# Hypergraph layer: more single-pass chunks in its first block, later LayerNorm steps there, and a reworked buffer order for the first incidence chunks

A Trainium2 kernel in raw Bass, reviewed for correctness before it was run.

## The reference

~~~python
import numpy as np
import jax
import jax.numpy as jnp
def _softmax(x, axis=-1):
    return jax.nn.softmax(x, axis=axis)
def _gelu(x):
    return jax.nn.gelu(x, approximate=True)
def _silu(x):
    return jax.nn.silu(x)
def _sigmoid(x):
    return jax.nn.sigmoid(x)
def _layernorm(x, axis=-1, eps=1e-05):
    m = jnp.mean(x, axis=axis, keepdims=True)
    v = jnp.var(x, axis=axis, keepdims=True)
    return (x - m) / jnp.sqrt(v + eps)
def _scatter_add(tgt, idx, src, axis=0):
    return tgt.at[idx].add(src)
def _segment_sum(src, seg, n):
    return jax.ops.segment_sum(src, seg, n)
kernel_name = 'mk_adj_preln_d2_adj_r2_7ed9c2'
def setup_inputs(seed: int=0):
    np.random.seed(seed)
    _w = jnp.asarray
    def _rec_inputs():
        import jax
        import jax.numpy as jnp
        _gk = jax.random.key(seed)
        x = 7.22e-05 + 1 * jax.random.normal(jax.random.fold_in(_gk, 1), (4096, 256), jnp.float32)
        _a = jax.random.bernoulli(jax.random.fold_in(_gk, 2), 0.000488281, (4096, 4096))
        _a = jnp.logical_or(_a, jnp.eye(4096, dtype=bool))
        _af = _a.astype(jnp.float32)
        _af = _af * jax.random.uniform(jax.random.fold_in(_gk, 3), (4096, 4096), jnp.float32, 0.05, 1)
        adj = _af
        return (x, adj)
    x, adj = _rec_inputs()
    def _L0_gnn_setup():
        import jax, jax.numpy as jnp
        import numpy as np
        N, NFEAT, NHID = (8192, 256, 256)
        def _gc_layer(x, adj, W):
            support = adj @ x
            h = jnp.concatenate([x, support], axis=1)
            return h @ W
        key = jax.random.key(seed)
        k1, k2, k3, k4 = jax.random.split(key, 4)
        x = jax.random.normal(k1, (N, NFEAT), dtype=jnp.float32)
        adj = jax.random.uniform(k2, (N, N), dtype=jnp.float32)
        stdv1 = 1.0 / np.sqrt(NHID)
        W1 = jax.random.uniform(k3, (2 * NFEAT, NHID), dtype=jnp.float32, minval=-stdv1, maxval=stdv1)
        W2 = jax.random.uniform(k4, (2 * NHID, NHID), dtype=jnp.float32, minval=-stdv1, maxval=stdv1)
        return {'x': x, 'adj': adj, 'W1': W1, 'W2': W2}
    _L0_gnn_all = _L0_gnn_setup()
    _L0_gnn_in = {k: v for k, v in _L0_gnn_all.items() if k in ('W1', 'W2')}
    del _L0_gnn_all
    def _L1_gnn_setup():
        import jax, jax.numpy as jnp
        import numpy as np
        N = 4096
        D = 256
        EPS = 1e-12
        key = jax.random.key(seed)
        k1, k2 = jax.random.split(key)
        cur = jax.random.normal(k1, (N, D), dtype=jnp.float32)
        incidence_m = jax.random.normal(k2, (N, N), dtype=jnp.float32)
        return {'cur': cur, 'incidence_m': incidence_m}
    _L1_gnn_all = _L1_gnn_setup()
    _L1_gnn_in = {k: v for k, v in _L1_gnn_all.items() if k in ()}
    del _L1_gnn_all
    return {'x': x, 'adj': adj, 'L0_gnn_W1': _L0_gnn_in['W1'], 'L0_gnn_W2': _L0_gnn_in['W2']}
def reference(x, adj, L0_gnn_W1, L0_gnn_W2):
    import jax
    import jax.numpy as jnp
    def _L0_gnn_ref(x, adj, W1, W2):
        import jax, jax.numpy as jnp
        import numpy as np
        N, NFEAT, NHID = (8192, 256, 256)
        def _gc_layer(x, adj, W):
            support = adj @ x
            h = jnp.concatenate([x, support], axis=1)
            return h @ W
        h = jax.nn.relu(_gc_layer(x, adj, W1))
        h = jax.nn.relu(_gc_layer(h, adj, W2))
        return h
    def _L1_gnn_ref(cur, incidence_m):
        import jax, jax.numpy as jnp
        import numpy as np
        N = 4096
        D = 256
        EPS = 1e-12
        mask = incidence_m > 0
        head = jax.lax.stop_gradient(mask.astype(incidence_m.dtype))
        head = head / jnp.maximum(jnp.sqrt(jnp.sum(head * head, axis=-1, keepdims=True)), EPS)
        inc = incidence_m + head
        edge_fea = inc @ cur
        edge_degree = jnp.sum(inc, axis=-1, keepdims=True)
        return edge_fea / edge_degree
    h = jnp.maximum(_layernorm(x, axis=-1), 0.0)
    x = x + _L0_gnn_ref(h, adj, L0_gnn_W1, L0_gnn_W2)
    h = jnp.maximum(_layernorm(x, axis=-1), 0.0)
    x = x + _L1_gnn_ref(h, adj)
    return x
_drawn_inputs = setup_inputs
def setup_inputs(seed=0):
    import zlib
    import numpy as np
    out = dict(_drawn_inputs(seed))
    spreads = {}
    factors = {}
    for name, (base, spread) in spreads.items():
        noise = np.random.default_rng([zlib.crc32(name.encode()), seed]).standard_normal(out[name].shape)
        drawn = base * np.exp(spread * noise) if base else spread * noise
        out[name] = jnp.asarray(drawn.astype(out[name].dtype))
    for name, factor in factors.items():
        out[name] = (out[name] * factor).astype(out[name].dtype)
    return out
~~~

## The kernel before

This version passed the check below.

Parts that the change does not touch are left out, as marked.

~~~python
import concourse.bass as bass
from concourse import mybir
from contextlib import ExitStack
P = 128
N = 4096
D = 256
K = D // P
BW = 512
NB = N // BW
IT = BW // P
CT = 2
CW = CT * BW
NC = N // (P * CT)
RING, RING_MORE = 4, 4
HI_RING = 4
LO_RING, LO_MORE = 2, 2
LN_EPS = 1e-5
NORM_EPS = 1e-12
GRAPH_1, GRAPH_2, HYPER = range(3)
WA_1, WB, WA_2 = range(3)
HI, LO = range(2)
WHOLE = range(1, NC, 2)
WHOLE_FIRST = range(NC // 2 - 1, NC - 2, 2)
TAKE = 1
MAKE = 3
SPLIT_MADE, SPLIT_MADE_HI = 5, 7
STATS, ROOT, RSTD = 5, 7, 7
NORM, SPLIT_NORM = 9, 9
WA_AT = (4, 9)
FOLD = 2
COUNT, COUNT_TAKE = 10, 14
FINISH = 9
LN_STEPS = 6
LN_HEAD = NB // 2
def gnn_kernel(nc, adj_t, x_rows, x_cols, w, out, h_mem, g_mem, x1_mem, rn_mem, rd_mem):
    f32, f32r = mybir.dt.float32, mybir.dt.float32r
    ALU, ACT = mybir.AluOpType, mybir.ActivationFunctionType
    with ExitStack() as ctx:
        def sb(name, shape, dt=f32, where=ctx):
            return where.enter_context(nc.sbuf_tensor(name, shape, dt))
        def sem(name):
            return ctx.enter_context(nc.semaphore(name))
        with ExitStack() as graph_only:
            g_lo_1 = sb("g_lo1", [P, N // P, D], f32r, graph_only)
        raw_more = sb("raw_more", [P, RING_MORE, CW])
        lo_more = sb("lo_more", [P, LO_MORE, CW], f32r)
        step_more = sb("step_more", [P, CW])
        rd_row = sb("rd_row", [P, CW])
        g_lo = [sb("g_lo0", [P, N // P, D], f32r), g_lo_1]
        with ExitStack() as head_only:
            x_all = sb("x_all", [P, NB, IT, D], f32, head_only)
        with ExitStack() as graph_only:
            g_hi_1 = sb("g_hi1", [P, N // P, D], f32r, graph_only)
        g_whole = sb("g_whole", [P, N // P, D])
        g_hi = [sb("g_hi0", [P, N // P, D], f32r), g_hi_1]
        raw = sb("raw", [P, RING, CW])
        hi = sb("hi", [P, HI_RING, CW], f32r)
        lo = sb("lo", [P, LO_RING, CW], f32r)
        w_hi = sb("w_hi", [P, 3, K, D], f32r)
        w_lo = sb("w_lo", [P, 3, K, D], f32r)
        xblk = sb("xblk", [P, K, BW])
        nat = sb("nat", [P, IT, D])
        acc = sb("acc", [P, CW])
        ident = sb("ident", [P, P])
        ones = sb("ones", [P, 2])
        ones_r = sb("ones_r", [P, 2], f32r)
        stats = sb("stats", [P, 2 * IT, 6])
        mv = sb("mv", [P, 2 * IT, 2])
        nmean2 = sb("nmean2", [P, 2 * IT])
        var = sb("var", [P, 2 * IT])
        root = sb("root", [P, 2 * IT])
        quot = sb("quot", [P, 2 * IT])
        rstd = sb("rstd", [P, 2 * IT])
        shift = sb("shift", [P, 2 * IT])
        cnt = sb("cnt", [P, N // P])
        rsum = sb("rsum", [P, N // P])
        col_a = sb("col_a", [P, N // P])
        col_b = sb("col_b", [P, N // P])
# ... lines 79 to 89 left out
        main = ctx.enter_context(nc.psum_tensor("main", [P, 2, K, BW], f32))
        turned = ctx.enter_context(nc.psum_tensor("turned", [P, K, BW], f32))
        made = ctx.enter_context(nc.psum_tensor("made", [P, IT, D], f32))
        turned_of = [turned[:, :, :], main[:, 0, :, :]]
        made_of = [made[:, :, :], main[:, 1, :, :].rearrange("p k (t d) -> p (k t) d", d=D)]
        raw_full = [sem(f"raw_full{r}") for r in range(RING + RING_MORE)]
        inc_ready = sem("inc_ready")
        hi_ready = sem("hi_ready")
        lo_ready = sem("lo_ready")
# ... lines 99 to 143 left out
        def blocks(eng, one):
            for layer in (GRAPH_1, GRAPH_2, HYPER):
                for b in range(2):
                    one(NB * layer + b, layer, b, b)
# ... lines 148 to 151 left out
        def is_first(q):
            return isinstance(q, int) and q == 0
        def is_at(q, number):
            return isinstance(q, int) and q == number
        def before(q, layer, b):
            if isinstance(b, int) and b == 0:
                return layer - 1, NB - 1
            return layer, b - 1
        def tiles(b):
            return bass.ds(b * IT, IT)
        W_ORDER = [(1, WB), (0, WA_1), (2, WA_2), (3, WB)]
        w_raw = [xblk[:, n, :].rearrange("p (k d) -> p k d", k=K) for n in range(2)]
        w_raw += [nat[:, 2 * n:2 * n + 2, :] for n in range(2)]
        def whole(q, layer, c):
            return layer == HYPER and c in (WHOLE_FIRST if is_at(q, 2 * NB) else WHOLE)
        def split_list(q, layer):
            return [c for c in range(NC) if not whole(q, layer, c)]
        def splits(q, layer, c):
            here = sum(not whole(q, layer, a) for a in range(c))
            if layer != HYPER or is_at(q, 2 * NB):
                return q * NC + here
            return (q - (2 * NB + 1)) * (NC - len(WHOLE)) + (2 * NB + 1) * NC - len(WHOLE_FIRST) + here
        def chunk_before(q, layer, c, back):
            if c >= back:
                return q, layer, c - back
            return q - 1, before(q, layer, b_of(q, layer))[0], c - back + NC
        def b_of(q, layer):
            return q - NB * layer
        def ring_of(layer):
            return RING + RING_MORE if layer == HYPER else RING
        def raw_at(layer, c):
            r = c % ring_of(layer)
            return raw[:, r, :] if r < RING else raw_more[:, r - RING, :]
        def wait_raw(eng, q, layer, c):
            ring = ring_of(layer)
            loads = 16 * (c // ring + 1)
            if layer != HYPER:
                eng.wait_ge(raw_full[c % ring], q * (16 * NC // ring) + loads)
            else:
                if c % ring < RING:
                    loads += 2 * NB * (16 * NC // RING)
                eng.wait_ge(raw_full[c % ring], (q - 2 * NB) * (16 * NC // ring) + loads)
        def lo_ring(layer):
            return LO_RING + LO_MORE if layer == HYPER else LO_RING
        def lo_at(q, layer, c):
            r = slot(q, layer, c, lo_ring(layer))
            return lo[:, r, :] if r < LO_RING else lo_more[:, r - LO_RING, :]
        def lo_free(q, layer, c):
            n = split_list(q, layer).index(c)
            if is_at(q, 2 * NB) and n < LO_RING:
                return last_of_slot(q, layer, c, LO_RING)
            if is_at(q, 2 * NB) and n < LO_RING + LO_MORE:
                return q * NC
            return last_of_slot(q, layer, c, lo_ring(layer))
        def last_of_slot(q, layer, c, ring):
            n = split_list(q, layer).index(c) - ring
            if n >= 0:
                return q * NC + (split_list(q, layer)[n] + 1)
            was = before(q, layer, b_of(q, layer))[0]
            return (q - 1) * NC + (split_list(q - 1, was)[n] + 1)
        def slot(q, layer, c, ring):
            return split_list(q, layer).index(c) % ring
        @block.sync
        def _(sp):
            def load_chunk(layer, b, c):
                sp.dma_start(raw_at(layer, c), adj_t[b, c, :, :]).then_inc(raw_full[c % ring_of(layer)], 16)
            for i in range(LN_HEAD):
                sp.dma_start(x_all[:, 2 * i:2 * i + 2, :, :], x_rows[2 * i:2 * i + 2, :, :, :].rearrange(
                    "b p t d -> p b t d")).then_inc(x_loaded[i], 16)
            for c in range(RING):
                load_chunk(GRAPH_1, 0, c)
            for b in range(NB):
# ... lines 224 to 229 left out
            def one(q, layer, b, half):
                for c in range(NC):
                    if is_first(q) and c < RING:
                        continue
                    new = is_at(q, 2 * NB) and RING <= c < RING + RING_MORE
                    back = RING if is_at(q, 2 * NB) and c < RING else ring_of(layer)
                    old_q, old_layer, old_c = chunk_before(q, layer, c, back)
                    if new:
                        sp.wait_ge(chunk_done, q * NC)
                    elif whole(old_q, old_layer, old_c):
                        sp.wait_ge(chunk_done, old_q * NC + (old_c + 1))
                    else:
                        sp.wait_ge(hi_ready, splits(old_q, old_layer, old_c + 1))
                        sp.wait_ge(lo_ready, splits(old_q, old_layer, old_c + 1))
                    load_chunk(layer, b, c)
            blocks(sp, one)
        @block.gpsimd
        def _(pool):
# ... lines 248 to 254 left out
            def load_h(q, layer, b, k):
                if not (is_first(q) and k == 0):
                    pool.wait_ge(h_used, q * K + k)
                pool.dma_start(h_old[:, :, :].bitcast(f32), h_mem[layer, b, k, :, :, :]).then_inc(h_loaded, 16)
# ... lines 259 to 266 left out
            def load_x_cols(b):
                if not is_at(b, 0):
                    pool.wait_ge(made_done, b + 2 * NB)
                load_xblk(x_cols[b, :, :])
# ... lines 271 to 333 left out
            def last(b, half, more):
                load_xblk(x1_mem[b, :, :])
                spread(rd_row[:, 0:BW], rd_mem, b, rd_loaded)
                if more:
                    pool.wait_ge(inc_ready, b * NC + NC)
                    spread(rn_row[:, half, :], rn_mem, b + 2, rn_loaded[half])
                pool.wait_ge(xblk_ready, b + (NB + 1))
# ... lines 341 to 350 left out
        def _(act):
# ... lines 352 to 357 left out
                act.wait_ge(var_ready, n)
                nc.scalar.activation(root[:, 0:width], var[:, 0:width], ACT.Sqrt).then_inc(root_ready, 1)
            def g_hi_from(source, dest, b):
                nc.scalar.activation(dest[:, tiles(b), :], source, ACT.Copy).then_inc(g_hi_ready, 1)
            def head_norm(i):
                ln_root(i + 1, 2 * IT)
                act.wait_ge(rstd_ready, i + 1)
                for b in range(2):
                    for t in range(IT):
                        n = b * IT + t
                        ins = nc.scalar.activation(x_all[:, 2 * i + b, t, :], x_all[:, 2 * i + b, t, :], ACT.Relu,
                                                   bias=shift[:, n:n + 1], scale=rstd[:, n:n + 1])
                    ins.then_inc(normed, 1)
            def head_h(b):
                act.wait_ge(turned_done, b + 1)
                if b >= 2:
                    act.wait_ge(head_stored[b % 2], 32 * (b // 2))
                    act.wait_ge(made_done, b - 1)
                nc.scalar.activation(hi[:, b % 2, :], turned_of[b % 2], ACT.Copy).then_inc(h_hi_ready, 1)
            def head_g(b):
                act.wait_ge(made_done, b + 1)
                g_hi_from(made_of[b % 2], g_hi[0], b)
            act.wait_ge(const_step, 2)
            nc.scalar.activation(ones_r[:, :], ones[:, :], ACT.Copy).then_inc(ones_ready, 1)
            split_w(0)
            head_norm(0)
            split_w(1)
            split_w(2)
            for i in range(LN_HEAD):
                head_h(2 * i)
                head_h(2 * i + 1)
                if i + 1 < LN_HEAD:
                    head_norm(i + 1)
                head_g(2 * i)
                head_g(2 * i + 1)
            split_w(3)
            for half in range(2):
                act.wait_ge(head_stored[half], 32 * NB // 2)
            def after_graph_1(c, q, b, half):
                if c == TAKE:
                    act.wait_ge(chunk_done, q * NC)
                    if not is_at(q, 1):
                        act.wait_ge(h_stored, (q - 1) * 16)
                        act.wait_ge(made_done, q + (NB - 1))
                    nc.scalar.activation(h_new[:, HI, :, :], main[:, half, :, :], ACT.Relu).then_inc(h_hi_ready, 1)
                if c == SPLIT_MADE_HI:
                    act.wait_ge(made_done, q + NB)
                    g_hi_from(made[:, :, :], g_hi[1], b)
            def after_graph_2(c, q, b, half):
                if c == ROOT:
                    ln_root(q - NB + LN_HEAD, IT)
                if c == NORM:
                    act.wait_ge(rstd_ready, q - NB + LN_HEAD)
                    if is_at(q, NB + 1):
                        act.wait_ge(cols_done, NB)
                    else:
                        act.wait_ge(g_lo_ready, q + (NB - 1))
                        act.wait_ge(g_stored, (q - (NB + 1)) * 16)
                    for t in range(IT):
                        ins = nc.scalar.activation(nat[:, t, :], made[:, t, :], ACT.Relu,
                                                   bias=shift[:, t:t + 1], scale=rstd[:, t:t + 1])
                    ins.then_inc(normed, 1)
                    act.wait_ge(normed, q)
                    g_hi_from(nat[:, :, :], g_hi[0], b)
            def after_counts(c, q, dest, b):
                if c == COUNT_TAKE:
                    act.wait_ge(cols_done, q)
                    nc.scalar.activation(dest[:, tiles(b)], turned[:, 0, 0:2 * IT:2], ACT.Copy).then_inc(cols_taken, 1)
            def take_row(number):
                act.wait_ge(row_turned, number)
                if number > 1:
                    act.wait_ge(row_stored, 16 * (number - 1))
                nc.scalar.activation(row[:, 0:P], turned[0:N // P, 0, 0:P], ACT.Copy).then_inc(row_ready, 1)
            def split_chunk(q, layer, c):
                if layer == HYPER:
                    act.wait_ge(inc_ready, (q - 2 * NB) * NC + (c + 1))
                else:
                    wait_raw(act, q, layer, c)
                if not (is_first(q) and c < HI_RING):
                    act.wait_ge(chunk_done, last_of_slot(q, layer, c, HI_RING))
                nc.scalar.activation(hi[:, slot(q, layer, c, HI_RING), :], raw_at(layer, c), ACT.Copy
                                     ).then_inc(hi_ready, 1)
            def one(q, layer, b, half):
                for c in range(NC):
                    if not whole(q, layer, c):
                        split_chunk(q, layer, c)
                    if not is_first(q):
                        was, last_b = before(q, layer, b)
                        if was == GRAPH_1:
                            after_graph_1(c, q, last_b, 1 - half)
                            after_counts(c, q, cnt, last_b)
                        if was == GRAPH_2:
                            after_graph_2(c, q, last_b, 1 - half)
                            after_counts(c, q, rsum, last_b)
                    if is_at(q, NB) and c == NC - 1:
                        act.wait_ge(cols_step, 1)
                        nc.scalar.activation(col_b[:, :], col_a[:, :], ACT.Sqrt).then_inc(norm_root, 1)
                    if is_at(q, NB + 1) and c == 5:
                        take_row(1)
                    if is_at(q, 2 * NB + 1) and c == 3:
                        take_row(2)
            blocks(act, one)
        @block.vector
        def _(dve):
            def lo_of(dest, value, high, relu=False):
                if relu:
                    return nc.vector.scalar_tensor_tensor(out=dest, in0=value, scalar=0.0, in1=high.bitcast(f32),
                                                          op0=ALU.max, op1=ALU.subtract)
                return nc.vector.tensor_tensor(dest, value, high.bitcast(f32), ALU.subtract)
            def split_w(n):
                dve.wait_ge(w_hi_ready, n + 1)
                lo_of(w_lo[:, W_ORDER[n][1], :, :], w_raw[n], w_hi[:, W_ORDER[n][1], :, :]).then_inc(w_lo_ready, 1)
            def ln_sums(sources, at=0):
                for t, source in enumerate(sources):
                    ins = nc.vector.bn_stats(stats[:, at + t, :], source)
                return ins
            def ln_stats(sums, n, width):
                step = (n - 1) * LN_STEPS
# ... lines 476 to 501 left out
            def head_sums(b):
                return ln_sums([x_all[:, b, t, :] for t in range(IT)], b % 2 * IT)
            def head_h(b):
                dve.wait_ge(h_hi_ready, b + 1)
# ... lines 506 to 512 left out
            ln_stats(head_sums(1), 1, 2 * IT)
            ln_rstd(1, 2 * IT)
            for n in range(3):
                split_w(n)
            for i in range(LN_HEAD):
                more = i + 1 < LN_HEAD
                if more:
                    dve.wait_ge(x_loaded[i + 1], 16)
                    dve.wait_ge(normed, 2 * i + 2)
                    head_sums(2 * i + 2)
                    ln_stats(head_sums(2 * i + 3), i + 2, 2 * IT)
                head_h(2 * i)
                head_h(2 * i + 1)
                if more:
                    ln_rstd(i + 2, 2 * IT)
                head_g(2 * i)
                head_g(2 * i + 1)
            split_w(3)
            def sum_chunk(q, layer, c):
                chunk = raw_at(layer, c)
                if not (is_first(q) and c == 0):
                    dve.wait_ge(acc_step, q * NC + c)
                dest = acc[:, :]
                if c == NC - 1:
                    dest = acc_end[layer]
                    if not is_first(q):
                        dve.wait_ge(cols_done, q)
                    if is_at(q, NB):
                        dve.wait_ge(h_stored, 16 * NB)
                if layer == GRAPH_1 and c == 0:
                    ins = nc.vector.tensor_scalar(dest, chunk, 0.0, None, ALU.is_gt)
                elif layer == GRAPH_1:
                    ins = nc.vector.scalar_tensor_tensor(out=dest, in0=chunk, scalar=0.0, in1=acc[:, :],
                                                         op0=ALU.is_gt, op1=ALU.add)
                elif c == 0:
                    ins = nc.vector.tensor_copy(dest, chunk)
                else:
                    ins = nc.vector.tensor_tensor(dest, acc[:, :], chunk, ALU.add)
                ins.then_inc(acc_step, 1)
            def fold(q, was):
                dve.wait_ge(acc_step, q * NC)
                nc.vector.tensor_tensor(folded[was], acc_end[was][:, 0:BW], acc_end[was][:, BW:CW],
                                        ALU.add).then_inc(fold_ready, 1)
            def split_chunk(q, layer, c):
                if not (is_first(q) and c < LO_RING):
                    dve.wait_ge(chunk_done, lo_free(q, layer, c))
                dve.wait_ge(hi_ready, splits(q, layer, c + 1))
                lo_of(lo_at(q, layer, c), raw_at(layer, c),
                      hi[:, slot(q, layer, c, HI_RING), :]).then_inc(lo_ready, 1)
            def incidence(q, c, half):
                scale = rn_row[:, half, :].rearrange("p (a n) -> p a n", a=1).broadcast_to([P, CT, BW])
                if is_at(q, 2 * NB) and c == 0:
                    dve.wait_ge(acc_step, q * NC)
                elif is_at(q, 2 * NB) and c == 1:
                    dve.wait_ge(chunk_done, q * NC)
                else:
                    dve.wait_ge(inc_ready, (q - 2 * NB) * NC + (c - 1))
                nc.vector.scalar_tensor_tensor(
                    out=(acc, step_more)[c % 2][:, :].rearrange("p (t n) -> p t n", t=CT),
                    in0=raw_at(HYPER, c).rearrange("p (t n) -> p t n", t=CT), scalar=0.0, in1=scale,
                    op0=ALU.is_gt, op1=ALU.mult).then_inc(acc_step, 1)
            def add_incidence(q, c):
                dve.wait_ge(acc_step, q * NC + (c + 1))
                nc.vector.tensor_tensor(raw_at(HYPER, c), raw_at(HYPER, c), (acc, step_more)[c % 2][:, :],
                                        ALU.add).then_inc(inc_ready, 1)
            def behind(q, layer, c):
                old_q, old_layer, old_c = chunk_before(q, layer, c, 1)
                if old_layer == HYPER:
                    add_incidence(old_q, old_c)
                old_q, old_layer, old_c = chunk_before(q, layer, c, 2)
                if old_layer == HYPER and not whole(old_q, old_layer, old_c):
                    split_chunk(old_q, old_layer, old_c)
            def after_graph_1(c, q, b, half):
                if c == TAKE:
                    dve.wait_ge(h_hi_ready, q + NB)
                    lo_of(h_new[:, LO, :, :], main[:, half, :, :], h_new[:, HI, :, :],
                          relu=True).then_inc(h_lo_ready, 1)
                if c == SPLIT_MADE:
                    dve.wait_ge(g_hi_ready, q + NB)
                    lo_of(g_lo[1][:, tiles(b), :], made[:, :, :], g_hi[1][:, tiles(b), :]).then_inc(g_lo_ready, 1)
            def after_graph_2(c, q, b, half):
                if c == TAKE:
                    dve.wait_ge(chunk_done, q * NC)
                    dve.wait_ge(xblk_loaded, (q - NB) * 16)
                    nc.vector.scalar_tensor_tensor(out=xblk[:, :, :], in0=main[:, half, :, :], scalar=0.0,
                                                   in1=xblk[:, :, :], op0=ALU.max, op1=ALU.add
                                                   ).then_inc(xblk_ready, 1)
                if c == STATS:
                    dve.wait_ge(made_done, q + NB)
                    ln_stats(ln_sums([made[:, t, :] for t in range(IT)]), q - NB + LN_HEAD, IT)
                if c == RSTD:
                    ln_rstd(q - NB + LN_HEAD, IT)
                if c == SPLIT_NORM:
                    dve.wait_ge(g_hi_ready, q + NB)
                    lo_of(g_lo[0][:, tiles(b), :], nat[:, :, :], g_hi[0][:, tiles(b), :]).then_inc(g_lo_ready, 1)
            def after_hyper(q, half):
                dve.wait_ge(chunk_done, q * NC)
                dve.wait_ge(rd_loaded, (q - 2 * NB) * 16)
                scale = rd_row[:, 0:BW].rearrange("p (a n) -> p a n", a=1).broadcast_to([P, K, BW])
                result = nat[:, :, :].rearrange("p t d -> p (t d)").rearrange("p (k n) -> p k n", k=K)
                nc.vector.tensor_tensor(result, main[:, half, :, :], scale, ALU.mult).then_inc(product, 1)
                dve.wait_ge(product, q - 2 * NB)
                dve.wait_ge(xblk_loaded, (q - NB) * 16)
                nc.vector.tensor_tensor(xblk[:, :, :], result, xblk[:, :, :], ALU.add).then_inc(xblk_ready, 1)
            def norms():
                dve.wait_ge(norm_root, 1)
                nc.vector.reciprocal(rn[:, :], col_b[:, :]).then_inc(cols_step, 1)
                dve.wait_ge(cols_step, 2)
                nc.vector.tensor_tensor(rn[:, :], rn[:, :], col_a[:, :], ALU.mult).then_inc(cols_step, 1)
                dve.wait_ge(cols_step, 3)
                nc.vector.tensor_tensor(rn[:, :], rn[:, :], col_b[:, :], ALU.add).then_inc(cols_step, 1)
                dve.wait_ge(cols_step, 4)
                nc.vector.tensor_scalar(rn[:, :], rn[:, :], 0.5, NORM_EPS, ALU.mult, ALU.max).then_inc(cols_step, 1)
                dve.wait_ge(cols_step, 5)
                nc.vector.reciprocal(rn[:, :], rn[:, :]).then_inc(cols_step, 1)
            def degrees():
                dve.wait_ge(cols_taken, 2 * NB)
                nc.vector.tensor_tensor(col_a[:, :], cnt[:, :], rn[:, :], ALU.mult).then_inc(cols_step, 1)
                dve.wait_ge(cols_step, 7)
                nc.vector.tensor_tensor(col_a[:, :], col_a[:, :], rsum[:, :], ALU.add).then_inc(cols_step, 1)
                dve.wait_ge(cols_step, 8)
                nc.vector.reciprocal(rdeg[:, :], col_a[:, :]).then_inc(cols_step, 1)
            def one(q, layer, b, half):
                for c in range(NC):
                    wait_raw(dve, q, layer, c)
                    if layer == HYPER:
                        if c == 0:
                            loads = 1 if isinstance(b, int) else None
                            if loads:
                                dve.wait_ge(rn_loaded[half], 16)
                            else:
                                dve.wait_ge(rn_loaded[half], (b - half) * 8 + 16)
                        incidence(q, c, half)
                        behind(q, layer, c)
                    else:
                        sum_chunk(q, layer, c)
                        split_chunk(q, layer, c)
                    if not is_first(q):
                        was, last_b = before(q, layer, b)
                        if was == GRAPH_1:
                            after_graph_1(c, q, last_b, 1 - half)
                        if was == GRAPH_2:
                            after_graph_2(c, q, last_b, 1 - half)
                        if was != HYPER and c == FOLD:
                            fold(q, was)
                        if was == HYPER and c == FINISH:
                            after_hyper(q, 1 - half)
                    if is_at(q, NB) and c == NC - 2:
                        dve.wait_ge(cols_taken, NB)
                        nc.vector.tensor_scalar(col_a[:, :], cnt[:, :], NORM_EPS * NORM_EPS, None,
                                                ALU.max).then_inc(cols_step, 1)
                    if is_at(q, NB) and c == NC - 1:
                        norms()
                    if is_at(q, 2 * NB) and c == NC - 1:
                        degrees()
            blocks(dve, one)
            behind(3 * NB, HYPER, 0)
            after_hyper(3 * NB, 1)
        @block.tensor
        def _(pe):
            def three(dest, stationary, moving, start, stop):
                nc.tensor.matmul(dest, stationary[HI], moving[HI], start=start, stop=False)
                nc.tensor.matmul(dest, stationary[LO], moving[HI], start=False, stop=False)
                return nc.tensor.matmul(dest, stationary[HI], moving[LO], start=False, stop=stop)
            def times_wb(dest, h):
                for t in range(IT):
                    for k in range(K):
                        ins = three(dest[:, t, :], [part[:, k, t * P:(t + 1) * P] for part in h],
                                    (w_hi[:, WB, k, :], w_lo[:, WB, k, :]), k == 0, k == K - 1)
                ins.then_inc(made_done, 1)
            def head_turn(b):
                pe.wait_ge(normed, b + 1)
                for t in range(IT):
                    for k in range(K):
                        ins = nc.tensor.transpose(turned_of[b % 2][:, k, t * P:(t + 1) * P],
                                                  x_all[:, b, t, k * P:(k + 1) * P], ident[:, :])
                ins.then_inc(turned_done, 1)
            def head_times(b):
                pe.wait_ge(h_lo_ready, b + 1)
                if b >= 2:
                    pe.wait_ge(g_lo_ready, b - 1)
                times_wb(made_of[b % 2], [part[:, b % 2, :].rearrange("p (k n) -> p k n", k=K)
# ... lines 695 to 714 left out
            def sum_columns(q, was):
                pe.wait_ge(fold_ready, q)
                if not is_at(q, 1):
                    pe.wait_ge(cols_taken, q - 1)
                if is_at(q, NB + 1):
                    pe.wait_ge(row_ready, 1)
                for t in range(IT):
# ... lines 722 to 728 left out
            def after_graph_1(c, q):
                if c == MAKE:
                    if is_at(q, 1):
                        pe.wait_ge(w_lo_ready, 4)
                    pe.wait_ge(h_lo_ready, q + NB)
# ... lines 734 to 744 left out
            def one(q, layer, b, half):
                if layer == GRAPH_1 and is_first(q):
                    pe.wait_ge(g_lo_ready, NB)
                elif not (isinstance(q, int) and q < 2):
                    if layer == GRAPH_1 or is_at(q, NB) or is_at(q, NB + 1):
                        pe.wait_ge(h_lo_ready, q + (NB - 1))
                    else:
                        pe.wait_ge(xblk_ready, q - (NB + 1))
                if isinstance(b, int) and b == 0 and layer:
                    pe.wait_ge(g_lo_ready, (layer + 1) * NB - 1)
                at = layer % 2
                for c in range(NC):
                    if isinstance(b, int) and b == 0 and layer and c * CT == (NB - 1) * IT:
                        pe.wait_ge(g_lo_ready, (layer + 1) * NB)
                    ends = c == NC - 1
                    if whole(q, layer, c):
                        if is_at(q, 2 * NB) or is_at(q, 2 * NB + 1):
                            pe.wait_ge(g_loaded[c * CT // IT], 16)
                        pe.wait_ge(inc_ready, (q - 2 * NB) * NC + (c + 1))
                        for s in range(CT):
                            for f in range(K):
                                ins = nc.tensor.matmul(main[:, half, f, :],
                                                       g_whole[:, c * CT + s, f * P:(f + 1) * P],
                                                       raw_at(layer, c)[:, s * BW:(s + 1) * BW],
                                                       start=c + s == 0, stop=ends and s == CT - 1)
                    else:
                        pe.wait_ge(hi_ready, splits(q, layer, c + 1))
                        pe.wait_ge(lo_ready, splits(q, layer, c + 1))
                        parts = (hi[:, slot(q, layer, c, HI_RING), :], lo_at(q, layer, c))
                        for s in range(CT):
                            for f in range(K):
                                g = [m[at][:, c * CT + s, f * P:(f + 1) * P] for m in (g_hi, g_lo)]
                                ins = three(main[:, half, f, :], g,
                                            [part[:, s * BW:(s + 1) * BW] for part in parts],
                                            c + s == 0, ends and s == CT - 1)
                    ins.then_inc(chunk_done, 1)
                    if layer != HYPER and c in WA_AT:
                        times_wa(q, layer, half, WA_AT.index(c))
                    if not is_first(q):
                        was, last_b = before(q, layer, b)
                        if was == GRAPH_1:
                            after_graph_1(c, q)
                        if was == GRAPH_2:
                            after_graph_2(c, q)
                        if was != HYPER and c == COUNT:
                            sum_columns(q, was)
                    if is_at(q, NB + 1) and c == 1:
                        turn_cols(rn, 6, 1)
                    if is_at(q, 2 * NB + 1) and c == 1:
                        turn_cols(rdeg, 9, 2)
            blocks(pe, one)
def kernel(x, adj, L0_gnn_W1, L0_gnn_W2):
# ... lines 797 to 801 left out
    arrays = {
        "adj_t": adj.reshape(NB, BW, NC, CT, P).transpose(0, 2, 4, 3, 1).reshape(NB, NC, P, CW),
        "x_rows": x.reshape(NB, IT, P, D).transpose(0, 2, 1, 3),
        "x_cols": x.reshape(NB, BW, K, P).transpose(0, 3, 2, 1).reshape(NB, P, K * BW),
# ... lines 806 to 809 left out
    ins = [nc.dram_tensor(name, a.shape, f32, kind="ExternalInput").ap() for name, a in arrays.items()]
    out = nc.dram_tensor("out", (NB, P, K * BW), f32, kind="ExternalOutput").ap()
    h_mem = nc.dram_tensor("h_mem", (2, NB, K, P, 2, BW), f32, kind="Internal").ap()
    g_mem = nc.dram_tensor("g_mem", (NB, P, IT, D), f32, kind="Internal").ap()
    x1_mem = nc.dram_tensor("x1_mem", (NB, P, K * BW), f32, kind="Internal").ap()
    rn_mem = nc.dram_tensor("rn_mem", (NB, BW), f32, kind="Internal").ap()
    rd_mem = nc.dram_tensor("rd_mem", (NB, BW), f32, kind="Internal").ap()
    gnn_kernel(nc, *ins, out, h_mem, g_mem, x1_mem, rn_mem, rd_mem)
    result = run_bass_kernel_spmd(nc, [arrays], core_ids=[0]).results[0]["out"]
    return np.ascontiguousarray(result.reshape(NB, P, K, BW).transpose(0, 3, 2, 1)).reshape(N, D)
~~~

## The change

The first hypergraph block now takes eight of its sixteen adjacency chunks whole instead of four, which saves hi/lo splits and two thirds of the matmuls on those chunks. In that block the LayerNorm of the last graph block moves to later chunks, so Vector and Scalar feed the first split chunks sooner. The first chunks keep their incidence step in `acc` and add it at once, so Vector need not wait for the last graph matmuls before it may write `step_more`, which lies in memory that the graph layers used. From chunk `RING + 1` the two step buffers alternate as before.

~~~diff
--- before.py
+++ after.py
@@ -19,14 +19,15 @@
 GRAPH_1, GRAPH_2, HYPER = range(3)
 WA_1, WB, WA_2 = range(3)
 HI, LO = range(2)
 WHOLE = range(1, NC, 2)
-WHOLE_FIRST = range(NC // 2 - 1, NC - 2, 2)
+WHOLE_FIRST = range(3 * NC // 8, NC - NC // NB)
 TAKE = 1
 MAKE = 3
 SPLIT_MADE, SPLIT_MADE_HI = 5, 7
 STATS, ROOT, RSTD = 5, 7, 7
 NORM, SPLIT_NORM = 9, 9
+STATS_HYPER, ROOT_HYPER, RSTD_HYPER, NORM_HYPER, SPLIT_NORM_HYPER = 7, 7, 9, 9, 12
 WA_AT = (4, 9)
 FOLD = 2
 COUNT, COUNT_TAKE = 10, 14
 FINISH = 9
@@ -403,11 +404,12 @@
                 if c == SPLIT_MADE_HI:
                     act.wait_ge(made_done, q + NB)
                     g_hi_from(made[:, :, :], g_hi[1], b)
             def after_graph_2(c, q, b, half):
-                if c == ROOT:
+                late = is_at(q, 2 * NB)
+                if c == (ROOT_HYPER if late else ROOT):
                     ln_root(q - NB + LN_HEAD, IT)
-                if c == NORM:
+                if c == (NORM_HYPER if late else NORM):
                     act.wait_ge(rstd_ready, q - NB + LN_HEAD)
                     if is_at(q, NB + 1):
                         act.wait_ge(cols_done, NB)
                     else:
@@ -558,28 +560,31 @@
                     dve.wait_ge(chunk_done, lo_free(q, layer, c))
                 dve.wait_ge(hi_ready, splits(q, layer, c + 1))
                 lo_of(lo_at(q, layer, c), raw_at(layer, c),
                       hi[:, slot(q, layer, c, HI_RING), :]).then_inc(lo_ready, 1)
+            def step_at(q, c):
+                return acc[:, :] if c % 2 == 0 or is_at(q, 2 * NB) and c < RING else step_more[:, :]
             def incidence(q, c, half):
                 scale = rn_row[:, half, :].rearrange("p (a n) -> p a n", a=1).broadcast_to([P, CT, BW])
                 if is_at(q, 2 * NB) and c == 0:
                     dve.wait_ge(acc_step, q * NC)
-                elif is_at(q, 2 * NB) and c == 1:
+                elif is_at(q, 2 * NB) and c == RING + 1:
                     dve.wait_ge(chunk_done, q * NC)
+                elif is_at(q, 2 * NB) and c < RING:
+                    dve.wait_ge(inc_ready, c)
                 else:
                     dve.wait_ge(inc_ready, (q - 2 * NB) * NC + (c - 1))
                 nc.vector.scalar_tensor_tensor(
-                    out=(acc, step_more)[c % 2][:, :].rearrange("p (t n) -> p t n", t=CT),
+                    out=step_at(q, c).rearrange("p (t n) -> p t n", t=CT),
                     in0=raw_at(HYPER, c).rearrange("p (t n) -> p t n", t=CT), scalar=0.0, in1=scale,
                     op0=ALU.is_gt, op1=ALU.mult).then_inc(acc_step, 1)
             def add_incidence(q, c):
                 dve.wait_ge(acc_step, q * NC + (c + 1))
-                nc.vector.tensor_tensor(raw_at(HYPER, c), raw_at(HYPER, c), (acc, step_more)[c % 2][:, :],
+                nc.vector.tensor_tensor(raw_at(HYPER, c), raw_at(HYPER, c), step_at(q, c),
                                         ALU.add).then_inc(inc_ready, 1)
             def behind(q, layer, c):
-                old_q, old_layer, old_c = chunk_before(q, layer, c, 1)
-                if old_layer == HYPER:
-                    add_incidence(old_q, old_c)
+                if not (is_at(q, 2 * NB) and c < RING):
+                    add_incidence(*chunk_before(q, layer, c, 1)[::2])
                 old_q, old_layer, old_c = chunk_before(q, layer, c, 2)
                 if old_layer == HYPER and not whole(old_q, old_layer, old_c):
                     split_chunk(old_q, old_layer, old_c)
             def after_graph_1(c, q, b, half):
@@ -596,14 +601,15 @@
                     dve.wait_ge(xblk_loaded, (q - NB) * 16)
                     nc.vector.scalar_tensor_tensor(out=xblk[:, :, :], in0=main[:, half, :, :], scalar=0.0,
                                                    in1=xblk[:, :, :], op0=ALU.max, op1=ALU.add
                                                    ).then_inc(xblk_ready, 1)
-                if c == STATS:
+                late = is_at(q, 2 * NB)
+                if c == (STATS_HYPER if late else STATS):
                     dve.wait_ge(made_done, q + NB)
                     ln_stats(ln_sums([made[:, t, :] for t in range(IT)]), q - NB + LN_HEAD, IT)
-                if c == RSTD:
+                if c == (RSTD_HYPER if late else RSTD):
                     ln_rstd(q - NB + LN_HEAD, IT)
-                if c == SPLIT_NORM:
+                if c == (SPLIT_NORM_HYPER if late else SPLIT_NORM):
                     dve.wait_ge(g_hi_ready, q + NB)
                     lo_of(g_lo[0][:, tiles(b), :], nat[:, :, :], g_hi[0][:, tiles(b), :]).then_inc(g_lo_ready, 1)
             def after_hyper(q, half):
                 dve.wait_ge(chunk_done, q * NC)
@@ -641,8 +647,10 @@
                             if loads:
                                 dve.wait_ge(rn_loaded[half], 16)
                             else:
                                 dve.wait_ge(rn_loaded[half], (b - half) * 8 + 16)
+                        if is_at(q, 2 * NB) and 0 < c < RING:
+                            add_incidence(q, c - 1)
                         incidence(q, c, half)
                         behind(q, layer, c)
                     else:
                         sum_chunk(q, layer, c)
~~~

## The check

The check is the build for the chip, then a run in the instruction-level simulator with its race detector on. The run must end, and the outputs must be finite and agree with the reference within bounds. The ways it can end:

A. it passes
B. a data race: two accesses to the same memory (SBUF, PSUM or DRAM) that nothing orders, a PSUM bank conflict among them
C. a semaphore race: a wait that different increments can meet, or an increment or clear that is not ordered with a wait and can change what the wait sees
D. deadlock or hang: instructions wait on each other for ever, whether the build finds the cycle, the simulator stops, or the run times out
E. NaN or inf turns up in an output or on the way
F. wrong values: finite, but they differ from the reference by more than the check allows
G. a read of memory that was never written or still holds another tile's data, or an access out of bounds
H. the build refuses the kernel: no space, an operand or instruction that the hardware rules do not allow, or a check of the builder such as low-precision accumulation
I. the chip stops the program with an error

## The review, before the run

With these constants NC = 16, NB = 8 and RING = 4. The changed block is q = 16, and `acc_step` stands at 256 when it begins.

**Step buffers `acc` and `step_more` (Vector writes and reads).** By `step_at`, chunks 0 to 3 of q = 16 use `acc`, chunk 4 uses `acc` because it is even, and chunk 5 is the first to use `step_more`. The Vector trips are:
- c=0: `incidence(16,0)` writes `acc` after `acc_step` 256. `behind` adds nothing.
- c=1: `add_incidence(16,0)` makes `inc_ready` 1. `incidence(16,1)` waits for 1 and writes `acc`. Safe.
- c=2 and c=3: the same pattern, with adds of chunks 1 and 2 and waits for 2 and 3. Safe.
- c=4: `0 < c < RING` is false, so chunk 3 is not added first. `incidence(16,4)` takes the last branch and waits for `inc_ready >= 3`, which is only the add of chunk 2. It then writes `acc`, which still holds chunk 3's step.
- Still c=4: `behind` now calls `add_incidence(16,3)`. It reads `step_at(16,3)`, which is `acc`, after `acc_step >= 260`. The write by chunk 4 raises `acc_step` to 261, so the wait does not cover it.

The write by `incidence(16,4)` and the read by `add_incidence(16,3)` are therefore unordered. The two writes of `acc` by chunks 3 and 4 have no wait between them either. The Trainium skill's page on VectorE says that program order on Vector does not make a read after a write safe without a semaphore. This kernel waits on its own Vector semaphores elsewhere for the same reason.

Even in strict program order, chunk 3 would receive chunk 4's incidence, so the values would be wrong too. The old code put chunk 3 in `step_more`, which made the wait for 3 sufficient at c=4. The special case should reach through c = RING in the early add, the wait and the `behind` guard.

**After that.** At c=5 `chunk_done >= 256` guards `step_more`. At c=6 `inc_ready >= 5` covers the add of chunk 4, and at c=7 `>= 6` covers chunk 5. Entering q=17, waits for 15 and 16 cover chunks 14 and 15. All safe.

**`behind` without the layer test.** `[::2]` yields (q, c). For c=0 and q>16 it gives (q-1, 15), and the tail call `behind(24, HYPER, 0)` gives (23, 15). Sixteen adds per block remain.

**Split counts.** `WHOLE_FIRST` is now 6..13, so the split list is 0..5, 14, 15. `splits` subtracts `len(WHOLE_FIRST)` = 8, which matches. Eight is a multiple of 4, so hi and lo slots carry over into q=17. `last_of_slot` with negative n picks 4, 5, 14, 15, the right owners. For n of 2 and 3, `lo_free` still waits for all graph matmuls.

**Raw ring.** Slots 6 and 7, and slots 0 to 5 on the second use, wait on `chunk_done` for whole owners and on hi/lo counts for split owners. Consistent.

**`g_whole`.** Chunks 6..13 need blocks 3..6, the same blocks as 7, 9, 11, 13 needed. The last graph block (chunks 14, 15) stays split and waits for `g_lo_ready` 24.

**LayerNorm timing.** Vector stats at 7, Scalar root at 7, Vector rstd at 9, Scalar norm at 9, Vector split at 12. Each producer comes before its consumer in every queue. Tensor needs the result only at c=14, so no cycle appears. `COUNT` at 10, `COUNT_TAKE` at 14 and `degrees` at 15 also resolve.

**Shapes and space.** No new buffers, dtypes or operand forms. Every whole chunk's matmul keeps its old shape.

Least trust: trip c == RING of the first hypergraph block. The race detector should report `acc` before any output is compared. If it took same-engine order as enough, the result would be wrong values in rows 0..511.

A 3%, B 83%, C 1%, D 2%, E 0.5%, F 9%, G 0.5%, H 0.5%, I 0.5%.

Forecast: B.

## The result

The version failed with a data race.

~~~text
RaceCondition: Single-core race (core 0)
WRITE(acc) without proper synchronization with prior op WRITE(acc) which is DVE instruction #801, but this WRITE is only synchronized with DVE instructions through #800.
Prior Instruction I-3986 : DVE TensorScalarPtr wait:S[inc_ready]>=3 out=[dt.float32@acc_set:[[1024, 128], [1, 1024]]] in=[dt.float32@raw_set+3072:[[4096, 128], [1, 1024]], 0, dt.float32@rn_row_set:[[1024, 128], [0, 2], [1, 512]]] op0=AluOpType.is_gt reverse0=False op1=AluOpType.mult reverse1=False apply_transpose=False is_tensor_scalar_addr=False is_scalar_tensor_tensor=True is_tensor_tensor_scan=False negate_second_output=False  update:S[acc_step]++1
Current Instruction I-3992 : DVE TensorScalarPtr wait:S[inc_ready]>=3 out=[dt.float32@acc_set:[[1024, 128], [1, 1024]]] in=[dt.float32@raw_more_set:[[4096, 128], [1, 1024]], 0, dt.float32@rn_row_set:[[1024, 128], [0, 2], [1, 512]]] op0=AluOpType.is_gt reverse0=False op1=AluOpType.mult reverse1=False apply_transpose=False is_tensor_scalar_addr=False is_scalar_tensor_tensor=True is_tensor_tensor_scan=False negate_second_output=False  update:S[acc_step]++1
~~~

## The repair

A later version passed the same check. Against the failing version:

~~~diff
--- before.py
+++ after.py
@@ -563,32 +563,32 @@
                       hi[:, slot(q, layer, c, HI_RING), :]).then_inc(lo_ready, 1)
             def step_at(q, c):
                 return acc[:, :] if c % 2 == 0 or is_at(q, 2 * NB) and c < RING else step_more[:, :]
             def incidence(q, c, half):
                 scale = rn_row[:, half, :].rearrange("p (a n) -> p a n", a=1).broadcast_to([P, CT, BW])
                 if is_at(q, 2 * NB) and c == 0:
                     dve.wait_ge(acc_step, q * NC)
                 elif is_at(q, 2 * NB) and c == RING + 1:
                     dve.wait_ge(chunk_done, q * NC)
-                elif is_at(q, 2 * NB) and c < RING:
+                elif is_at(q, 2 * NB) and c <= RING:
                     dve.wait_ge(inc_ready, c)
                 else:
                     dve.wait_ge(inc_ready, (q - 2 * NB) * NC + (c - 1))
                 nc.vector.scalar_tensor_tensor(
                     out=step_at(q, c).rearrange("p (t n) -> p t n", t=CT),
                     in0=raw_at(HYPER, c).rearrange("p (t n) -> p t n", t=CT), scalar=0.0, in1=scale,
                     op0=ALU.is_gt, op1=ALU.mult).then_inc(acc_step, 1)
             def add_incidence(q, c):
                 dve.wait_ge(acc_step, q * NC + (c + 1))
                 nc.vector.tensor_tensor(raw_at(HYPER, c), raw_at(HYPER, c), step_at(q, c),
                                         ALU.add).then_inc(inc_ready, 1)
             def behind(q, layer, c):
-                if not (is_at(q, 2 * NB) and c < RING):
+                if not (is_at(q, 2 * NB) and c <= RING):
                     add_incidence(*chunk_before(q, layer, c, 1)[::2])
                 old_q, old_layer, old_c = chunk_before(q, layer, c, 2)
                 if old_layer == HYPER and not whole(old_q, old_layer, old_c):
                     split_chunk(old_q, old_layer, old_c)
             def after_graph_1(c, q, b, half):
                 if c == TAKE:
                     dve.wait_ge(h_hi_ready, q + NB)
                     lo_of(h_new[:, LO, :, :], main[:, half, :, :], h_new[:, HI, :, :],
                           relu=True).then_inc(h_lo_ready, 1)
@@ -642,19 +642,19 @@
                 for c in range(NC):
                     wait_raw(dve, q, layer, c)
                     if layer == HYPER:
                         if c == 0:
                             loads = 1 if isinstance(b, int) else None
                             if loads:
                                 dve.wait_ge(rn_loaded[half], 16)
                             else:
                                 dve.wait_ge(rn_loaded[half], (b - half) * 8 + 16)
-                        if is_at(q, 2 * NB) and 0 < c < RING:
+                        if is_at(q, 2 * NB) and 0 < c <= RING:
                             add_incidence(q, c - 1)
                         incidence(q, c, half)
                         behind(q, layer, c)
                     else:
                         sum_chunk(q, layer, c)
                         split_chunk(q, layer, c)
                     if not is_first(q):
                         was, last_b = before(q, layer, b)
                         if was == GRAPH_1:
~~~

## Which parts matter

Each of these was run through the same check:

- only the part of the repair at lines 572 to 572 (from `elif is_at(q, 2 * NB) and c < RING:`) of the failing version: deadlocked ("DeadlockException: Deadlock detected! / simulate(): machine quiescent with 31 timeline(s) still parked — deadlock: /   core 0 I-1455: parked on SemWait { wait: SyncWait { sync_type: semaphore, id: 130, ant_name: Some("normed"), wait_mode: sem_ge_imm, wait_value: Some(16), wait_reg: None }, receive_overhead_ns: 8 }")
- only the part of the repair at lines 585 to 585 (from `if not (is_at(q, 2 * NB) and c < RING):`) of the failing version: failed with a data race, as before
- only the part of the repair at lines 651 to 651 (from `if is_at(q, 2 * NB) and 0 < c < RING:`) of the failing version: failed with a data race ("RaceCondition: Single-core race (core 0) / WRITE(acc) without proper synchronization with prior op READ(acc) which is DVE instruction #803, but this WRITE is only synchronized with DVE instructions through #801. / Prior Instruction I-3992 : DVE TensorTensor wait:S[acc_step]>=260 out=[dt.float32@raw_set+3072:[[4096, 128], [1, 1024]]] in=[dt.float32@raw_set+3072:[[4096, 128], [1, 1024]], dt.float32@acc_set:[[1024, 128], [1, 1024]]] op=AluOpType.add  update:S[inc_ready]++1")
- the repair without its part at lines 572 to 572 (from `elif is_at(q, 2 * NB) and c < RING:`) of the failing version: failed with a data race ("RaceCondition: Single-core race (core 0) / WRITE(acc) without proper synchronization with prior op READ(acc) which is DVE instruction #803, but this WRITE is only synchronized with DVE instructions through #801. / Prior Instruction I-3992 : DVE TensorTensor wait:S[acc_step]>=260 out=[dt.float32@raw_set+3072:[[4096, 128], [1, 1024]]] in=[dt.float32@raw_set+3072:[[4096, 128], [1, 1024]], dt.float32@acc_set:[[1024, 128], [1, 1024]]] op=AluOpType.add  update:S[inc_ready]++1")
- the repair without its part at lines 585 to 585 (from `if not (is_at(q, 2 * NB) and c < RING):`) of the failing version: failed with a data race ("RaceCondition: Single-core race (core 0) / READ(acc) without proper synchronization with prior op WRITE(acc) which is DVE instruction #804, but this READ is only synchronized with DVE instructions through #803. / Prior Instruction I-3994 : DVE TensorScalarPtr wait:S[inc_ready]>=4 out=[dt.float32@acc_set:[[1024, 128], [1, 1024]]] in=[dt.float32@raw_more_set:[[4096, 128], [1, 1024]], 0, dt.float32@rn_row_set:[[1024, 128], [0, 2], [1, 512]]] op0=AluOpType.is_gt reverse0=False op1=AluOpType.mult reverse1=False apply_transpose=False is_tensor_scalar_addr=Fals")
- the repair without its part at lines 651 to 651 (from `if is_at(q, 2 * NB) and 0 < c < RING:`) of the failing version: deadlocked ("DeadlockException: Deadlock detected! / simulate(): machine quiescent with 30 timeline(s) still parked — deadlock: /   core 0 I-1455: parked on SemWait { wait: SyncWait { sync_type: semaphore, id: 130, ant_name: Some("normed"), wait_mode: sem_ge_imm, wait_value: Some(16), wait_reg: None }, receive_overhead_ns: 8 }")

## Why

**The fault.** `step_at` puts chunks 0 to 3 of the first hypergraph block (q = 16) in `acc`, through `is_at(q, 2 * NB) and c < RING`. Chunk 4 also gets `acc`, because `c % 2 == 0`. So five steps in a row share one buffer. The other three tests that belong to this arrangement stop one trip too early:
- `if is_at(q, 2 * NB) and 0 < c < RING:` makes no early add at c = 4.
- `elif is_at(q, 2 * NB) and c < RING:` sends c = 4 to the general wait, `(q - 2 * NB) * NC + (c - 1)`, which is 3.
- `if not (is_at(q, 2 * NB) and c < RING):` leaves the add of chunk 3 to `behind`, after `incidence(16, 4)`.

**The message.** At c = 3 Vector issues the add of chunk 2, `incidence(16, 3)` and the split of chunk 1, in that order. Chunk 3's step is the prior instruction: it waits for `inc_ready` 3 and reads `raw_set+3072`, which is slot 3 of 1024 elements. Chunk 4's step is the current one: it reads `raw_more_set` and again waits for 3. The third `inc_ready` increment is the add of chunk 2, #800, while the earlier write of `acc` is #801. Nothing orders the two writes.

The add of chunk 3 follows. It waits for `acc_step` 256 + 4 = 260, but chunk 4 makes 261, so its read of `acc` is unordered too. Even in strict program order chunk 3 would receive chunk 4's step.

**The repair.** Three edits turn `c < RING` into `c <= RING`, and the runs of parts show that none can be left out.
- **Line 651** adds chunk 3 before `incidence(16, 4)`. Alone, the new write of `acc` still races with the add's read, #803, because the wait is still 3. It is covered only through #801, which the add's own wait for 260 supplies. The repair without line 572 gives the same report.
- **Line 572** raises the wait to 4, the early add's increment. Alone, on Vector, `incidence(16, 4)` stands first and waits for 4, while the add that makes 4 stands behind it in `behind`. Vector stops. Scalar stops at its c = 3 split, which needs `inc_ready` 4.
- **Line 585** stops `behind` adding chunk 3 a second time. Without it that duplicate reads `acc` after chunk 4's write, #804, while covered only through #803. Alone it leaves the original race.
- **Lines 572 and 585 without 651** leave no add of chunk 3 at all. The next add, of chunk 4, comes at c = 5, behind the waiting `incidence(16, 4)`, so this deadlocks.

The printed `normed` wait for 16 is a consequence of these stops. The head gives 8 increments and q = 9 to 16 give one each; the sixteenth is Scalar's at c = 9 of q = 16. Which engine holds I-1455 is not shown.

The repair is a cure. It moves the read ahead of the overwrite and makes the overwrite wait for that read.

`WHOLE_FIRST`, the `_HYPER` step positions and the `[::2]` form are unchanged in the passing version, so they did not cause the failure.

**Not settled.** The run stopped at the race, so the wrong values of the failing version were not observed. A repair that puts chunk 4's step elsewhere was not run.

## On a chip

Yes: in the code's own order on Vector, chunk 4's step overwrites `acc` before chunk 3's add reads it, so chunk 3 would get the wrong incidence with no error, which rests on the code. The Trainium skill's page "VectorE: DVE Perf Modes" adds that a read just after a write on the same engine can be stale without a semaphore. No chip run is shown.

## The review in hindsight

The review was right in letter, buffer and trip. The deciding step was to walk c = 0 to 4 with real counts: `incidence(16,4)` "takes the last branch and waits for `inc_ready >= 3`, which is only the add of chunk 2", followed by the comparison of 260 against 261.

It described the write-then-read pair first and the two writes second. The tool reported the two writes, because chunk 4's write comes before the late add in program order. Both pairs were named, so this does not change the forecast.

Its proposed remedy, to "reach through c = RING in the early add, the wait and the `behind` guard", is the repair that passed, and the partial runs confirm that all three places are needed. Its closed suspicions about split counts, ring slots and LayerNorm timing are in line with the later pass, where that code is unchanged.

## What to carry to other kernels

When a special case changes which buffer the first few trips use, walk one trip past its end and ask which buffer that trip uses and whose release its wait names. Here the first trip of the general rule fell on the same buffer as the last special one, and the general wait of two trips back was one increment short. Move the consumer, the wait and the guard against a second consumer together: each proper subset run here either raced or deadlocked.
